# A change to a kernel

A Trainium2 kernel in raw Bass. Each change is traced through the code before it is run; then its result is given, and at the end why.

## The inputs

From the reference program:

~~~python
kernel_name = 'mk_adj_preln_d2_adj_r2_c246d4'
~~~

The reference program's inputs, by name, type and shape:

~~~text
x: float32 [32, 256, 512]
adj: float32 [256, 256]
L0_gnn_W_lang: float32 [512, 512]
L0_gnn_W_grav: float32 [512, 512]
L0_gnn_W_V: float32 [512, 512]
L0_gnn_W_O: float32 [512, 512]
L0_gnn_gate_logit: float32 []
L0_gnn_log_sigma: float32 []
L1_gnn_bias: float32 [512]
~~~

## The kernel

This version passes the check below. Parts that the changes do not touch are left out, as marked.

~~~python
from contextlib import ExitStack
import concourse.bass as bass
from concourse import mybir
F32 = mybir.dt.float32
F32R = mybir.dt.float32r
ALU = mybir.AluOpType
ACT = mybir.ActivationFunctionType
P = 128
LN_EPS = 1e-5
EPS = 1e-8
def adjacency_block(nc, x, adj, w_lang_t, w_grav_t, w_v, w_o_t, gate_logit, log_sigma, bias, out):
    B, N, D = x.shape
    DC = D // P
    NC = N // P
    GP = 2
    C = GP * NC
    PAIRS = B // GP
    assert (D, N) == (512, 256) and PAIRS % 2 == 0 and PAIRS >= 4 and DC == C == 4
    x_pairs = x.rearrange("(p g) (k r) d -> p r (g k) d", g=GP, r=P)
    out_pairs = out.rearrange("(p g) (k r) d -> p r (g k) d", g=GP, r=P)
    with ExitStack() as ctx:
        def sb(name, shape, dt=F32):
            return ctx.enter_context(nc.sbuf_tensor(name, shape, dt))
        def hi_lo(name, shape):
            return [sb(name + "_hi", shape, F32R), sb(name + "_lo", shape, F32R)]
        def sem(name):
            return ctx.enter_context(nc.semaphore(name))
        ring = [ctx.enter_context(nc.psum_tensor(f"ring{j}", [P, 512], F32)) for j in range(3)]
        rows = ctx.enter_context(nc.psum_tensor("rows", [P, GP, N], F32))
        gram = [[ctx.enter_context(nc.psum_tensor(f"gram{b}{k}", [P, 2, N], F32)) for k in range(NC)] for b in range(GP)]
        flat = lambda bank: bank[:].rearrange("p k n -> p (k n)")
        k_turned = [gram[b][0] for b in range(GP)]
        L, G = 0, 1
        PLACES = [(name, j) for name in ("yl_lo", "yg_lo", "x1_ready", "v_lo") for j in range(4)]
        TURNS_AND_OUTPUTS = [("hT_lo", 0), ("hT_lo", 1), ("out_ready", 0), ("hT_lo", 2), ("out_ready", 1), ("hT_lo", 3),
                             ("out_ready", 2), ("out_ready", 3)]
        H_TURNED = {0: (gram[0][0], 0), 1: (gram[0][1], 0), 3: (gram[1][0], 1)}
        PLACES += [place for place in TURNS_AND_OUTPUTS if place[0] != "hT_lo" or place[1] not in H_TURNED]
        assert len(PLACES) % 3 == 0
        def place_of(name, j):
            return PLACES.index((name, j))
        ident = sb("ident", [P, P])
        ones = sb("ones", [P, P])
        ones_r = sb("ones_r", [P, P], F32R)
# ... lines 45 to 54 left out
        x1 = sb("x1", [P, C, D])
# ... lines 56 to 60 left out
        kl = [kernels[:, b].rearrange("p (k n) -> p k n", k=NC) for b in range(GP)]
        kg = [kernels[:, GP + b].rearrange("p (k n) -> p k n", k=NC) for b in range(GP)]
        q_sb = sb("q_sb", [P, C, 2 * N])
        kT = [hi_lo(f"kT{b}", [P, NC, N]) for b in range(GP)]
        h1s = hi_lo("h1s", [P, C, D])
        sq_b = sb("sq_b", [P, GP, N])
        unused = adj_raw[:].rearrange("p k n -> p (k n)").bitcast(mybir.dt.bfloat16).rearrange("p (a c n) -> p a c n", a=2, c=C)
        inexact = kT[0][0][:].rearrange("p k n -> p (k n)")
        most_inexact, is_inexact = sb("most_inexact", [1, 1]), sb("is_inexact", [1, 1], mybir.dt.int32)
        def col(name, n=C, dt=F32):
            return sb("c_" + name, [P, n], dt)
# ... lines 72 to 75 left out
        nrm2, nrm2c, rn, sq = col("nrm2"), col("nrm2c"), col("rn"), col("sq")
# ... lines 77 to 83 left out
        names = """wait_carrier ld_x_0 ld_x_1 ld_x_2 ld_x_3 x_moved ld_adj ld_small ld_l_0 ld_l_1 ld_l_2 ld_l_3
# ... lines 85 to 88 left out
            c_wv_hi c_wv_lo c_wo_hi c_wo_lo mm_wvo c_vo_hi c_vo_lo c_vo_half
            stat0 var0 rstd0 norm0 h_ready mm_t hT_hi hT_lo
            mm_yl yl_hi yl_lo mm_yg yg_hi yg_lo mm_v v_hi v_lo
            mm_q q_copied mm_s dg_l dg_g nrm_c rn_ready mm_bcl kl_mask kl_sum
            mm_bcg sqb y_lin y_dist kg_exp kg_sum
            col_l col_g kg_scaled k_ready mm_kt kT_hi kT_lo
            mm_o x1_ready stat1 var1 rstd1 norm1 h1_f h1_hi h1_lo x1_bias mm_l out_ready""".split()
        S = {n: sem(n) for n in names}
        KIND = "lg"
        def after(eng, name, per, p, n):
            value = per * p + n
            if isinstance(value, int) and value <= 0:
                return
            eng.wait_ge(S[name], value)
        def standing_alone(eng):
            eng.sem_inc(S["wait_carrier"], 1)
        f = lambda t: t.bitcast(F32)
        def pairs(eng, one_pair, last_pair):
            one_pair(0, 0, first=True)
            later_pairs(eng, one_pair, last_pair)
# ... lines 109 to 111 left out
                one_pair(2 * turn + 2, 0)
            last_pair()
        def ring_bank(name, j):
            if name == "hT_lo" and j in H_TURNED:
                return flat(H_TURNED[j][0])
            return ring[place_of(name, j) % 3][:]
        GRAMS = [flat(gram[b][k]) for b in range(GP) for k in range(NC)]
        turned_bank = [GRAMS, [ring[0][:], ring[1][:], ring[2][:], flat(rows)]]
        low_banks = [(ring[0][:], ring[1][:]), (ring[2][:], flat(rows))]
        def low_place(kind, j):
            if j == 3:
                return low_banks[kind][0][:, 0:3 * P]
            return low_banks[kind][1][:, (j - 1) * P:(2 * j - 1) * P]
        LAST = PAIRS - 1
        LAST_BANKS = {
            ("x1_ready", 0): (flat(gram[0][1]), ("y_lin", GP, LAST, 1)),
            ("x1_ready", 1): (flat(gram[1][1]), ("y_lin", GP, LAST, 2)),
            ("x1_ready", 2): (flat(gram[0][0]), ("kT_lo", GP, LAST, 1)),
            ("x1_ready", 3): (flat(gram[1][0]), ("kT_lo", GP, LAST, 2)),
            ("out_ready", 0): (flat(rows), ("kl_sum", C, LAST, C)),
            ("out_ready", 1): (ring_bank("out_ready", 1), ("out_ready", C, LAST, 2)),
            ("out_ready", 2): (flat(gram[0][1]), ("x1_ready", C, LAST, 1)),
            ("out_ready", 3): (flat(gram[1][1]), ("x1_ready", C, LAST, 2)),
        }
        def is_last(q):
            return isinstance(q, int) and q == LAST
        def result_bank(name, j, q):
            return LAST_BANKS[name, j][0] if is_last(q) else ring_bank(name, j)
        def x1_of(q):
            return x_in[LAST % 2] if is_last(q) else x1
# ... lines 142 to 149 left out
        def _(sp):
            def load(p, par, c):
                sp.dma_start(x_in[par][:, c, :], x_pairs[p][:, c, :]).then_inc(S[f"ld_x_{c}"], 16)
            by_rows = lambda w: w.rearrange("(c r) e -> r c e", r=P)
            for j in range(DC):
                e = slice(j * P, (j + 1) * P)
                sp.dma_start(raw[L][:, :, e], by_rows(w_lang_t)[:, :, e]).then_inc(S[f"ld_l_{j}"], 16)
            for j in range(DC):
                e = slice(j * P, (j + 1) * P)
                sp.dma_start(raw[G][:, :, e], by_rows(w_grav_t)[:, :, e]).then_inc(S[f"ld_g_{j}"], 16)
            for c in range(C):
                load(0, 0, c)
            sp.dma_start(raw_v[:], by_rows(w_v)).then_inc(S["ld_wv"], 16)
            sp.dma_start(raw_o[:], by_rows(w_o_t)).then_inc(S["ld_wo"], 16)
            sp.dma_start(adj_raw[:], by_rows(adj)).then_inc(S["ld_adj"], 16)
            sp.wait_ge(S["c_wv_lo"], 1)
            for c in range(C):
                load(1, 1, c)
            def store(q, c):
                after(sp, "out_ready", C, q + 1, c + 1)
                sp.dma_start(out_pairs[q][:, c, :], x1_of(q)[:, c, :]).then_inc(S[f"st_out_{c}"], 16)
            def one_pair(p, par, first=False):
                if not first:
                    for c in range(C):
                        after(sp, "x_moved", C, p - 1, c + 1)
                        load(p + 1, 1 - par, c)
                    for c in range(C):
                        store(p - 1, c)
            def last_pair():
                for q in (LAST - 1, LAST):
                    for c in range(C):
                        store(q, c)
            pairs(sp, one_pair, last_pair)
            for c in range(C):
                sp.wait_ge(S[f"st_out_{c}"], 16 + 16 * PAIRS)
        @block.tensor
        def _(pe):
            def product(dst, lhs, rhs, terms, then=None, passes=((0, 0), (0, 1), (1, 0))):
                for t in range(terms):
                    for a, b in passes:
                        mm = pe.matmul(dst, lhs(a, t), rhs(b, t), start=(t == 0 and (a, b) == passes[0]),
                                       stop=(t == terms - 1 and (a, b) == passes[-1]))
                if then is not None:
                    mm.then_inc(S[then], 1)
            def bank(reader, j, p, prior=None):
                place = place_of(reader, j)
                name, j = PLACES[(place - 3) % len(PLACES)]
                ahead = {"hT_lo": 1, "x1_ready": -1}.get(name, 0)
                if prior is not None:
                    after(pe, *prior)
                else:
                    after(pe, name, 4, p + ahead - (place < 3), j + 1)
                return ring[place % 3][:]
            def turn_weights(kind):
                for j in range(DC):
                    pe.wait_ge(S[f"ld_{KIND[kind]}_{j}"], 16)
                    for c in range(DC):
                        mm = pe.transpose(turned_bank[kind][j][:, c * P:(c + 1) * P], raw[kind][:, c, j * P:(j + 1) * P], ident[:])
                    mm.then_inc(S["mm_wt_" + KIND[kind]], 1)
            def form_rows(kind):
                pe.wait_ge(S[f"wn_{KIND[kind]}_lo"], DC)
# ... lines 211 to 215 left out
            def form_low(kind):
                pe.wait_ge(S[f"a_{KIND[kind]}_hi"], DC)
                for j in range(1, DC):
                    for i in range(j):
                        mm = pe.transpose(low_place(kind, j)[:, i * P:(i + 1) * P],
                                          f(a_form[kind][0][:, i, j * P:(j + 1) * P]), ident[:])
                    mm.then_inc(S["mm_low_" + KIND[kind]], 1)
            def turn_h_chunk(p, j):
                if j == 0:
                    after(pe, "h_ready", C, p + 1, C)
                if j in H_TURNED:
                    dst, b = flat(H_TURNED[j][0]), H_TURNED[j][1]
                    after(pe, "kl_mask", GP, p, b + 1)
                    after(pe, "y_lin", GP, p, b + 1)
                else:
                    dst = bank("hT_lo", j, p)
                for c in range(C):
                    mm = pe.transpose(dst[:, c * P:(c + 1) * P], h[:, c, j * P:(j + 1) * P], ident[:])
                mm.then_inc(S["mm_t"], 1)
            def project_y(p, kind, js=range(DC)):
                for j in js:
                    name = f"y{KIND[kind]}_lo"
                    dst = bank(name, j, p)
                    if kind == L and j == 0:
                        after(pe, "v_lo", C, p - 1, C)
                    if kind == L and j == 2:
                        after(pe, "hT_lo", DC, p, 3)
                    a_hi, a_lo = a_form[kind]
                    for t in range(DC):
                        if kind == L and j == 0:
                            after(pe, "hT_hi", DC, p, t + 1)
                        pe.matmul(dst, a_hi[:, t, j * P:(j + 1) * P], hT[0][:, t, :], start=(t == 0), stop=False)
                    for t in range(j + 1):
                        mm = pe.matmul(dst, a_lo[:, t, j * P:(j + 1) * P], hT[0][:, t, :], start=False, stop=(t == j))
                    mm.then_inc(S[f"mm_y{KIND[kind]}"], 1)
            def project_v(p, js, first):
                for j in js:
                    dst = bank("v_lo", j, p, ("c_vo_lo", 0, 0, DC) if first and j < 3 else None)
                    product(dst, lambda a, t: hT[a][:, t, j * P:(j + 1) * P], lambda b, t: w_vo[b][:, t, :], DC, "mm_v",
                            ((0, 0), (0, 1), (1, 2)))
            def gram_products(p, b):
                after(pe, "yl_lo", DC, p, DC)
                after(pe, "yg_lo", DC, p, DC)
                after(pe, "hT_lo", DC, p, DC)
                after(pe, "kT_lo", GP, p - 1, b + 1)
                at = slice(b * N, (b + 1) * N)
                for k in range(NC):
                    c = NC * b + k
                    product(gram[b][k][:], lambda a, t: hT[a][:, t, c * P:(c + 1) * P], lambda a, t: y[a][:, :, t, at], DC, "mm_q")
            def mirror(p, b):
                after(pe, "q_copied", C, p, NC * (b + 1))
                for k in range(NC):
                    for kind in (G, L):
                        for j in range(NC):
                            at = kind * N + k * P
                            mm = pe.matmul(gram[b][k][:, kind, j * P:(j + 1) * P], q_sb[:, NC * b + j, at:at + P], ident[:],
                                           is_transpose=True, start=False, stop=True, skip_group_check=True)
                mm.then_inc(S["mm_s"], 1)
            def spread(column, done):
                for c in range(C):
                    b, k = divmod(c, NC)
                    mm = pe.transpose(rows[:, b, k * P:(k + 1) * P], column[:, c:c + 1].to_broadcast([P, P]), ident[:])
                mm.then_inc(S[done], 1)
            def spread_squares(p, first=False):
                if first:
                    pe.wait_ge(S["c_inexact"], 2)
                after(pe, "kl_sum", C, p - 1, C)
                after(pe, "dg_g", C, p, C)
                spread(sq, "mm_bcg")
            def spread_norms(p):
                after(pe, "sqb", 1, p, 1)
                after(pe, "rn_ready", 1, p, 1)
                spread(rn, "mm_bcl")
            def turn_k(q, bs=range(GP)):
                for b in bs:
                    after(pe, "k_ready", GP, q, b + 1)
                    if not is_last(q):
                        after(pe, "hT_lo", DC, q + 1, 4 if b else 1)
                    for m in range(NC):
                        for k in range(NC):
                            mm = pe.transpose(k_turned[b][:, m, k * P:(k + 1) * P], kl[b][:, k, m * P:(m + 1) * P], ident[:])
                    mm.then_inc(S["mm_kt"], 1)
            def free_bank(name, j, p):
                if is_last(p) and (name, j) == ("out_ready", 3):
                    return bank(name, j, p, ("v_lo", C, p, 3))
                if not is_last(p - 1):
                    return bank(name, j, p)
                dst, read = LAST_BANKS[name, j]
                after(pe, *read)
                return dst
            def attend(p, js=range(C)):
                for j in js:
                    b, k = divmod(j, NC)
                    dst = free_bank("x1_ready", j, p)
                    after(pe, "kT_lo", GP, p - 1, b + 1)
                    after(pe, "v_lo", C, p - 1, NC * (b + 1))
                    product(dst, lambda a, t: kT[b][a][:, t, k * P:(k + 1) * P], lambda a, t: v[a][:, NC * b + t, :], NC, "mm_o")
            def convolve(p, j, passes):
                b, m = divmod(j, NC)
                dst = free_bank("out_ready", j, p)
                after(pe, "h1_lo", C, p - 1, NC * (b + 1))
                product(dst, lambda a, t: adj2[a][:, t, m * P:(m + 1) * P], lambda a, t: h1s[a][:, NC * b + t, :], NC, "mm_l", passes)
            def one_pair(p, par, first=False, passes=None):
                project_y(p, L)
                if first:
                    pe.wait_ge(S["c_inexact"], 1)
                    pe.matmul(flat(rows), ones_r[:], inexact, start=True, stop=True).then_inc(S["mm_inexact"], 1)
                    pe.wait_ge(S["a_g_lo"], DC)
                    pe.wait_ge(S["a_g_twice"], DC - 1)
                    project_y(p, G)
                    pe.wait_ge(S["c_wv_lo"], 1)
                    pe.wait_ge(S["c_wo_lo"], 1)
                    for j in range(DC):
                        dst = bank("x1_ready", j, p, ("c_vo_lo", 0, 0, 1) if j == 3 else None)
                        product(dst, lambda a, t: wv_s[a][:, t, j * P:(j + 1) * P], lambda b, t: wo_s[b][:, t, :], DC, "mm_wvo")
                else:
                    project_y(p, G, (0, 1, 2))
                    turn_k(p - 1)
                    project_y(p, G, (3,))
                    attend(p)
                gram_products(p, 0)
                gram_products(p, 1)
                mirror(p, 0)
                if first:
                    pe.wait_ge(S["c_vo_half"], DC)
                project_v(p, (0,), first)
                mirror(p, 1)
                project_v(p, (1,), first)
                spread_squares(p, first)
                project_v(p, (2,), first)
                spread_norms(p)
                project_v(p, (3,), first)
                for name, j in TURNS_AND_OUTPUTS:
                    if name == "hT_lo":
                        turn_h_chunk(p, j)
                    elif not first:
                        convolve(p, j, passes)
            def last_pair(passes):
                project_y(LAST, L)
                project_y(LAST, G, (0, 1, 2))
                turn_k(LAST - 1)
                project_y(LAST, G, (3,))
                attend(LAST, (0,))
                gram_products(LAST, 0)
                attend(LAST, (1,))
                gram_products(LAST, 1)
                mirror(LAST, 0)
                attend(LAST, (2,))
                mirror(LAST, 1)
                attend(LAST, (3,))
                project_v(LAST, (0,), False)
                spread_squares(LAST)
                project_v(LAST, (1,), False)
                spread_norms(LAST)
                project_v(LAST, (2, 3), False)
                turn_k(LAST)
                convolve(LAST, 0, passes)
                attend(PAIRS, (0, 1))
                convolve(LAST, 1, passes)
                attend(PAIRS, (2, 3))
                convolve(LAST, 2, passes)
                convolve(LAST, 3, passes)
                for j in range(C):
                    convolve(PAIRS, j, passes)
# ... lines 380 to 397 left out
            def later(passes):
                later_pairs(pe, lambda p, par: one_pair(p, par, passes=passes), lambda: last_pair(passes))
# ... lines 400 to 406 left out
        def _(act):
            def round_hi(dst, src, done):
                act.activation(dst, src, ACT.Copy).then_inc(S[done], 1)
            def split_hi(p, made, place, dst, done, js=range(4)):
                for j in js:
                    after(act, made, 4, p, j + 1)
                    round_hi(dst[:, j, :], ring_bank(place, j), done)
            def split_y(p, kind, js):
                n = KIND[kind]
                split_hi(p, f"mm_y{n}", f"y{n}_lo", y[0][:, kind], f"y{n}_hi", js)
            def halve(p, made, bank, js=range(DC)):
                for j in js:
                    after(act, made, DC, p, j + 1)
                    act.activation(hT[0][:, j, :], bank(j), ACT.Copy, scale=0.5).then_inc(S["hT_hi"], 1)
            def normalise_h(p, par):
                after(act, "norm0", 1, p, 1)
                after(act, "mm_t", DC, p - 1, DC)
                if not (isinstance(p, int) and p < 2):
                    after(act, "h1_lo", C, p - 2, C)
                for c in range(C):
                    act.activation(h[:, c, :], x_in[par][:, c, :], ACT.Relu, bias=nm0[:, c:c + 1],
                                   scale=rs0[:, c:c + 1]).then_inc(S["h_ready"], 1)
# ... lines 429 to 436 left out
                        act.activation(h[:, c, :], x1_of(q)[:, c, :], ACT.Relu, **h1).then_inc(S["h1_f"], 1)
            def copy_q(p, cs):
                for c in cs:
                    after(act, "mm_q", C, p, c + 1)
                    act.activation(q_sb[:, c, :], GRAMS[c], ACT.Copy).then_inc(S["q_copied"], 1)
            def copy_sq_rows(p):
                after(act, "mm_bcg", 1, p, 1)
                act.activation(sq_b[:], rows[:], ACT.Copy).then_inc(S["sqb"], 1)
            def clamp_distance(q, b):
                after(act, "y_lin", GP, q, b + 1)
                for k in range(NC):
                    c = NC * b + k
                    act.activation(kg[b][:, k, :], kg[b][:, k, :], ACT.Relu, bias=sq[:, c:c + 1]).then_inc(S["y_dist"], 1)
            def gauss(q, b):
                after(act, "y_dist", C, q, NC * (b + 1))
                act.activation(kg[b][:], kg[b][:], ACT.Exp, scale=scal[:, NEG_INV:NEG_INV + 1]).then_inc(S["kg_exp"], 1)
            def scale_g(q, b):
                after(act, "col_g", 3 * GP, q, 3 * (b + 1))
                for k in range(NC):
                    c = NC * b + k
                    act.activation(kg[b][:, k, :], kg[b][:, k, :], ACT.Copy, scale=fac_g[:, c:c + 1]).then_inc(S["kg_scaled"], 1)
            def kernel_hi(q, bs=range(GP)):
                for b in bs:
                    after(act, "mm_kt", GP, q, b + 1)
                    round_hi(kT[b][0][:], k_turned[b][:], "kT_hi")
            def turned_weights_hi(kind):
                for j in range(DC):
                    act.wait_ge(S["mm_wt_" + KIND[kind]], j + 1)
                    round_hi(wn[kind][0][:, j, :], turned_bank[kind][j], f"wn_{KIND[kind]}_hi")
            def form_hi(kind, rows_of_a):
                for i in rows_of_a:
                    act.wait_ge(S["mm_a_" + KIND[kind]], i + 1)
                    round_hi(a_form[kind][0][:, i, i * P:D], GRAMS[i][:, i * P:D], f"a_{KIND[kind]}_hi")
# ... lines 470 to 498 left out
            def kernel_and_y(p):
                q = p - 1
                split_y(p, L, (0, 1))
                scale_g(q, 0)
                split_y(p, L, (2,))
                scale_g(q, 1)
                split_y(p, L, (3,))
                split_y(p, G, (0, 1, 2))
                kernel_hi(q)
                split_y(p, G, (3,))
            def one_pair(p, par, first=False):
                if first:
                    first_pair()
                else:
                    kernel_and_y(p)
                    copy_q(p, (0,))
                    normalise_h1(p - 1)
                    copy_q(p, (1, 2, 3))
                normalise_h(p + 1, 1 - par)
                split_hi(p, "mm_v", "v_lo", v[0], "v_hi", (0, 1))
                copy_sq_rows(p)
                clamp_distance(p, 0)
                clamp_distance(p, 1)
                split_hi(p, "mm_v", "v_lo", v[0], "v_hi", (2,))
                gauss(p, 0)
                gauss(p, 1)
                split_hi(p, "mm_v", "v_lo", v[0], "v_hi", (3,))
                halve(p + 1, "mm_t", lambda j: ring_bank("hT_lo", j))
            def last_pair():
                kernel_and_y(LAST)
                copy_q(LAST, range(C))
                split_hi(LAST, "mm_v", "v_lo", v[0], "v_hi", (0,))
                copy_sq_rows(LAST)
                for b in range(GP):
                    clamp_distance(LAST, b)
                    gauss(LAST, b)
                split_hi(LAST, "mm_v", "v_lo", v[0], "v_hi", (1,))
                normalise_h1(LAST - 1, (0,))
                scale_g(LAST, 0)
                split_hi(LAST, "mm_v", "v_lo", v[0], "v_hi", (2,))
                scale_g(LAST, 1)
                normalise_h1(LAST - 1, (1,))
                split_hi(LAST, "mm_v", "v_lo", v[0], "v_hi", (3,))
                kernel_hi(LAST)
                normalise_h1(LAST - 1, (2, 3))
                for b in range(GP):
                    normalise_h1(LAST, (NC * b, NC * b + 1), half=b)
            pairs(act, one_pair, last_pair)
        @block.vector
        def _(dve):
            def rest_lo(dst, src, hi, done):
                dve.tensor_tensor(dst, src, f(hi), ALU.subtract).then_inc(S[done], 1)
            def split_lo(p, made, place, dst, done, js=range(4)):
                for j in js:
                    after(dve, made, 4, p, j + 1)
                    rest_lo(dst[1][:, j, :], ring_bank(place, j), dst[0][:, j, :], done)
            def split_y(p, kind, js):
                n = KIND[kind]
                for j in js:
                    after(dve, f"y{n}_hi", DC, p, j + 1)
                    rest_lo(y[1][:, kind, j, :], ring_bank(f"y{n}_lo", j), y[0][:, kind, j, :], f"y{n}_lo")
# ... lines 560 to 564 left out
            def statistics(src, st, made, cs):
                for c in cs:
                    dve.bn_stats(st[:, c, :], src[:, c, :]).then_inc(S[made], 1)
# ... lines 568 to 581 left out
            def diagonals(p, b):
                after(dve, "mm_s", GP, p, b + 1)
                for kind, dst, scale, done in ((G, sq, 0.5, "dg_g"), (L, nrm2, 1.0, "dg_l")):
                    for k in range(NC):
                        c = NC * b + k
                        dve.tensor_tensor_reduce(unused[:, kind, c, :], gram[b][k][:, kind, k * P:(k + 1) * P], ident[:], scale, 0.0,
                                                 ALU.mult, ALU.add, dst[:, c:c + 1]).then_inc(S[done], 1)
            def mask_cosine(p, b):
                for k in range(NC):
                    ins = dve.scalar_tensor_tensor(out=kl[b][:, k, :], in0=gram[b][k][:, L, :], scalar=0.0, in1=mask[:, k, :],
                                                   op0=ALU.max, op1=ALU.mult)
                ins.then_inc(S["kl_mask"], 1)
            def sum_cosine(p):
                after(dve, "mm_bcl", 1, p, 1)
                for c in range(C):
                    b, k = divmod(c, NC)
                    after(dve, "kl_mask", GP, p, b + 1)
                    dve.tensor_tensor_reduce(kl[b][:, k, :], kl[b][:, k, :], rows[:, b, :], 1.0, 0.0,
                                             ALU.mult, ALU.add, sum_l[:, c:c + 1]).then_inc(S["kl_sum"], 1)
            def factor_l(p):
                n = 4
                after(dve, "kl_sum", C, p, C)
                dve.tensor_tensor(deg_l[:], rn[:], sum_l[:], ALU.mult).then_inc(S["col_l"], 1)
                after(dve, "col_l", n, p, 1)
                dve.tensor_scalar(degc_l[:], deg_l[:], EPS, None, ALU.max).then_inc(S["col_l"], 1)
                after(dve, "col_l", n, p, 2)
                dve.reciprocal(inv_l[:], degc_l[:]).then_inc(S["col_l"], 1)
                after(dve, "col_l", n, p, 3)
                dve.scalar_tensor_tensor(out=fac_l[:], in0=inv_l[:], scalar=scal[:, W_L:W_L + 1], in1=rn[:],
                                         op0=ALU.mult, op1=ALU.mult).then_inc(S["col_l"], 1)
            def distance(q, b):
                after(dve, "sqb", 1, q, 1)
                for k in range(NC):
                    ins = dve.scalar_tensor_tensor(out=kg[b][:, k, :], in0=gram[b][k][:, G, :], scalar=-1.0, in1=sq_b[:, b, :],
                                                   op0=ALU.mult, op1=ALU.add)
                ins.then_inc(S["y_lin"], 1)
            def sum_gauss(q, b):
                after(dve, "kg_exp", GP, q, b + 1)
                cs = slice(NC * b, NC * b + NC)
                for k in range(NC):
                    c = NC * b + k
                    dve.tensor_tensor_reduce(kg[b][:, k, :], kg[b][:, k, :], mask[:, k, :], 1.0, 0.0,
                                             ALU.mult, ALU.add, sum_g[:, c:c + 1]).then_inc(S["kg_sum"], 1)
                n = 3 * GP
                after(dve, "kg_sum", C, q, NC * (b + 1))
                dve.tensor_scalar(degc_g[:, cs], sum_g[:, cs], EPS, None, ALU.max).then_inc(S["col_g"], 1)
                after(dve, "col_g", n, q, 3 * b + 1)
                dve.reciprocal(inv_g[:, cs], degc_g[:, cs]).then_inc(S["col_g"], 1)
                after(dve, "col_g", n, q, 3 * b + 2)
                dve.tensor_scalar(fac_g[:, cs], inv_g[:, cs], scal[:, W_G:W_G + 1], None, ALU.mult).then_inc(S["col_g"], 1)
# ... lines 632 to 658 left out
            def finish(q, cs=range(C)):
                x1 = x1_of(q)
                for c in cs:
                    after(dve, "x1_bias", C, q, c + 1)
                    after(dve, "mm_l", C, q, c + 1)
                    dve.tensor_tensor(x1[:, c, :], x1[:, c, :], result_bank("out_ready", c, q), ALU.add).then_inc(S["out_ready"], 1)
            def square_adj():
                dve.wait_ge(S["ld_adj"], 16)
                squares = sq_b[:].rearrange("p b n -> p (b n)")
                dve.tensor_tensor(squares, adj_raw[:], adj_raw[:], ALU.mult).then_inc(S["c_adj2"], 1)
                dve.wait_ge(S["c_adj2"], 1)
                dve.tensor_copy(adj2[0][:], squares).then_inc(S["c_adj2"], 1)
                dve.wait_ge(S["c_adj2"], 2)
                rest_lo(adj2[1][:], squares, adj2[0][:], "c_adj2")
                dve.wait_ge(S["c_adj2"], 3)
                dve.tensor_scalar(inexact, f(adj2[1][:]).rearrange("p k n -> p (k n)"), 0.0, None, ALU.not_equal).then_inc(S["c_inexact"], 1)
            def scalars():
                s = lambda i: scal[:, i:i + 1]
                dve.wait_ge(S["c_exp"], 2)
                steps = [
                    lambda: dve.tensor_scalar(s(DEN), s(E_GATE), 1.0, None, ALU.add),
                    lambda: dve.reciprocal(s(W_L), s(DEN)),
                    lambda: dve.tensor_scalar(s(W_G), s(W_L), -1.0, 1.0, ALU.mult, ALU.add),
                    lambda: dve.scalar_tensor_tensor(out=s(TWO_S2), in0=s(SIGMA), scalar=2.0, in1=s(SIGMA), op0=ALU.mult, op1=ALU.mult),
                    lambda: dve.reciprocal(s(INV), s(TWO_S2)),
                    lambda: dve.tensor_scalar(s(NEG_INV), s(INV), -1.0, None, ALU.mult),
                ]
                for n, step in enumerate(steps):
                    step().then_inc(S["c_col"], 1)
                    dve.wait_ge(S["c_col"], n + 1)
# ... lines 689 to 701 left out
            dve.sem_inc(S["out_ready"], C)
# ... lines 703 to 716 left out
            def first_pair():
# ... lines 718 to 721 left out
                split_y(0, L, (2, 3))
                scalars()
                dve.wait_ge(S["mm_inexact"], 1)
                dve.tensor_reduce(most_inexact[:], rows[0:1].rearrange("p a n -> p (a n)"), mybir.AxisListType.X,
                                  ALU.max).then_inc(S["c_inexact"], 1)
                dve.wait_ge(S["c_inexact"], 2)
                dve.tensor_copy(is_inexact[:], most_inexact[:]).then_inc(S["c_inexact"], 1)
                dve.wait_ge(S["c_wo_hi"], 1)
                rest_lo(wo_s[1][:], raw_o[:], wo_s[0][:], "c_wo_lo")
# ... lines 731 to 738 left out
            def kernel_and_y(p):
                q = p - 1
                split_y(p, L, (0,))
                sum_gauss(q, 0)
                split_y(p, L, (1,))
                sum_gauss(q, 1)
                split_y(p, L, (2, 3))
                mix(q, 0)
                mix(q, 1)
                split_y(p, G, (0, 1, 2))
                kernel_lo(q)
                split_y(p, G, (3,))
            def one_pair(p, par, first=False):
                q = p - 1
                if first:
                    first_pair()
                else:
                    kernel_and_y(p)
                    residual(q)
                    mean_variance(q, st1, mv1, "stat1", "var1")
                    load_statistics(p + 1, 1 - par, range(C))
                    shift(q, mv1, rs1, nm1, "rstd1", "norm1")
                    mean_variance(p + 1, st0, mv0, "stat0", "var0")
                    split_h1(q, (0, 1))
                    shift(p + 1, mv0, rs0, nm0, "rstd0", "norm0")
                    split_h1(q, (2, 3))
                diagonals(p, 0)
                mask_cosine(p, 0)
                split_lo(p, "v_hi", "v_lo", v, "v_lo", (0,))
                diagonals(p, 1)
                mask_cosine(p, 1)
                split_lo(p, "v_hi", "v_lo", v, "v_lo", (1,))
                distance(p, 0)
                distance(p, 1)
                split_lo(p, "v_hi", "v_lo", v, "v_lo", (2,))
                sum_cosine(p)
                factor_l(p)
                split_lo(p, "v_hi", "v_lo", v, "v_lo", (3,))
                for name, j in TURNS_AND_OUTPUTS:
                    if name == "hT_lo":
                        twice_rest(p + 1, lambda j: ring_bank("hT_lo", j), (j,))
                    elif not first:
                        finish(q, (j,))
            def last_pair():
                before = LAST - 1
                v_lo = lambda j: split_lo(LAST, "v_hi", "v_lo", v, "v_lo", (j,))
                kernel_and_y(LAST)
                residual(before, (0, 1))
                diagonals(LAST, 0)
                mask_cosine(LAST, 0)
                residual(before, (2,))
                diagonals(LAST, 1)
                mask_cosine(LAST, 1)
                residual(before, (3,))
                mean_variance(before, st1, mv1, "stat1", "var1")
                v_lo(0)
                distance(LAST, 0)
                distance(LAST, 1)
                shift(before, mv1, rs1, nm1, "rstd1", "norm1")
                v_lo(1)
                sum_cosine(LAST)
                factor_l(LAST)
                sum_gauss(LAST, 0)
                v_lo(2)
                sum_gauss(LAST, 1)
                mix(LAST, 0)
                mix(LAST, 1)
                split_h1(before, (0, 1))
                v_lo(3)
                kernel_lo(LAST)
                residual(LAST, (0, 1))
                mean_variance(LAST, st1, mv1, "stat1", "var1", (0, 1))
                split_h1(before, (2, 3))
                shift(LAST, mv1, rs1, nm1, "rstd1", "norm1", (0, 1), 0)
                finish(before, (0,))
                residual(LAST, (2, 3))
                mean_variance(LAST, st1, mv1, "stat1", "var1", (2, 3))
                split_h1(LAST, (0,))
                finish(before, (1,))
                split_h1(LAST, (1,))
                finish(before, (2,))
                shift(LAST, mv1, rs1, nm1, "rstd1", "norm1", (2, 3), 1)
                affine_h1(dve, LAST, (2, 3), 1)
                split_h1(LAST, (2,))
                finish(before, (3,))
                split_h1(LAST, (3,))
                finish(LAST)
# ... lines 826 to 849 left out
                pool.tensor_scalar(nrm2c[:], nrm2[:], 2.0 * EPS * EPS, None, ALU.max).then_inc(S["nrm_c"], 1)
                after(pool, "nrm_c", 1, p, 1)
                after(pool, "col_l", 4, p - 1, 4)
                pool.tensor_tensor(rn[:], nrm2c[:], neg_half[:], ALU.pow).then_inc(S["rn_ready"], 1)
# ... lines 854 to 873 left out
            def one_pair(p, par, first=False):
                q = p - 1
                if not first:
                    move_x(q, 1 - par)
                    rstd(q, mv1, ve1, rs1, "var1", "rstd1")
                rstd_twice(p + 1)
                if not first:
                    affine_h1(pool, q)
                inverse_norms(p)
                if not first:
                    add_bias(q)
            def last_pair():
                before = LAST - 1
                move_x(before, 0)
                inverse_norms(LAST)
                rstd(before, mv1, ve1, rs1, "var1", "rstd1")
                affine_h1(pool, before)
                add_bias(before, (0, 1))
                rstd(LAST, mv1, ve1, rs1, "var1", "rstd1", (0, 1), half=0)
                add_bias(before, (2, 3))
                rstd(LAST, mv1, ve1, rs1, "var1", "rstd1", (2, 3), half=1)
                add_bias(LAST)
            pairs(pool, one_pair, last_pair)
def kernel(**inputs):
# ... lines 898 to 913 left out
    args = [nc.dram_tensor("in_" + name, a.shape, F32, kind="ExternalInput").ap() for name, a in arrays.items()]
    out = nc.dram_tensor("out", arrays["x"].shape, F32, kind="ExternalOutput").ap()
# ... lines 916 to 919 left out
~~~

## The check

Each version is built for the chip and then run in the instruction-level simulator with its race detector on. The run must end, and the outputs must be finite and agree with the reference within bounds. A version can fail by a data race, a semaphore race, a deadlock, NaN or inf, wrong values, a read of memory that it has not written, or a refusal by the build. The simulator fills memory that was never written with NaN and refuses most reads of bytes that still belong to an earlier tile.

## Change 1, to the kernel above

~~~diff
--- before.py
+++ after.py
@@ -25,8 +25,8 @@
             return [sb(name + "_hi", shape, F32R), sb(name + "_lo", shape, F32R)]
         def sem(name):
             return ctx.enter_context(nc.semaphore(name))
-        ring = [ctx.enter_context(nc.psum_tensor(f"ring{j}", [P, 512], F32)) for j in range(3)]
-        rows = ctx.enter_context(nc.psum_tensor("rows", [P, GP, N], F32))
+        RING = 4
+        ring = [ctx.enter_context(nc.psum_tensor(f"ring{j}", [P, 512], F32)) for j in range(RING)]
         gram = [[ctx.enter_context(nc.psum_tensor(f"gram{b}{k}", [P, 2, N], F32)) for k in range(NC)] for b in range(GP)]
         flat = lambda bank: bank[:].rearrange("p k n -> p (k n)")
         k_turned = [gram[b][0] for b in range(GP)]
@@ -34,9 +34,8 @@
         PLACES = [(name, j) for name in ("yl_lo", "yg_lo", "x1_ready", "v_lo") for j in range(4)]
         TURNS_AND_OUTPUTS = [("hT_lo", 0), ("hT_lo", 1), ("out_ready", 0), ("hT_lo", 2), ("out_ready", 1), ("hT_lo", 3),
                              ("out_ready", 2), ("out_ready", 3)]
-        H_TURNED = {0: (gram[0][0], 0), 1: (gram[0][1], 0), 3: (gram[1][0], 1)}
-        PLACES += [place for place in TURNS_AND_OUTPUTS if place[0] != "hT_lo" or place[1] not in H_TURNED]
-        assert len(PLACES) % 3 == 0
+        PLACES += TURNS_AND_OUTPUTS
+        assert len(PLACES) % RING == 0
         def place_of(name, j):
             return PLACES.index((name, j))
         ident = sb("ident", [P, P])
@@ -63,7 +62,12 @@
         q_sb = sb("q_sb", [P, C, 2 * N])
         kT = [hi_lo(f"kT{b}", [P, NC, N]) for b in range(GP)]
         h1s = hi_lo("h1s", [P, C, D])
-        sq_b = sb("sq_b", [P, GP, N])
+        sq_mem = nc.dram_tensor("sq_mem", [GP, P, NC], F32).ap()
+        rn_mem = nc.dram_tensor("rn_mem", [P, C], F32).ap()
+        sq_in = [q_sb[:, 0, b * N:(b + 1) * N] for b in range(GP)]
+        rn_in = q_sb[:, 1, :]
+        sq_row = [sq_in[b].rearrange("p (r k) -> p k r", k=NC) for b in range(GP)]
+        rn_row = [rn_in.rearrange("p (r c) -> p c r", c=C)[:, NC * b:NC * (b + 1), :] for b in range(GP)]
         unused = adj_raw[:].rearrange("p k n -> p (k n)").bitcast(mybir.dt.bfloat16).rearrange("p (a c n) -> p a c n", a=2, c=C)
         inexact = kT[0][0][:].rearrange("p k n -> p (k n)")
         most_inexact, is_inexact = sb("most_inexact", [1, 1]), sb("is_inexact", [1, 1], mybir.dt.int32)
@@ -89,8 +93,8 @@
             c_wv_hi c_wv_lo c_wo_hi c_wo_lo mm_wvo c_vo_hi c_vo_lo c_vo_half
             stat0 var0 rstd0 norm0 h_ready mm_t hT_hi hT_lo
             mm_yl yl_hi yl_lo mm_yg yg_hi yg_lo mm_v v_hi v_lo
-            mm_q q_copied mm_s dg_l dg_g nrm_c rn_ready mm_bcl kl_mask kl_sum
-            mm_bcg sqb y_lin y_dist kg_exp kg_sum
+            mm_q q_copied mm_s dg_l dg_g nrm_c rn_ready kl_mask kl_sum
+            put_sq ld_sq put_rn ld_rn y_lin y_dist kg_exp kg_sum
             col_l col_g kg_scaled k_ready mm_kt kT_hi kT_lo
             mm_o x1_ready stat1 var1 rstd1 norm1 h1_f h1_hi h1_lo x1_bias mm_l out_ready""".split()
         S = {n: sem(n) for n in names}
@@ -112,12 +116,10 @@
                 one_pair(2 * turn + 2, 0)
             last_pair()
         def ring_bank(name, j):
-            if name == "hT_lo" and j in H_TURNED:
-                return flat(H_TURNED[j][0])
-            return ring[place_of(name, j) % 3][:]
+            return ring[place_of(name, j) % RING][:]
         GRAMS = [flat(gram[b][k]) for b in range(GP) for k in range(NC)]
-        turned_bank = [GRAMS, [ring[0][:], ring[1][:], ring[2][:], flat(rows)]]
-        low_banks = [(ring[0][:], ring[1][:]), (ring[2][:], flat(rows))]
+        turned_bank = [GRAMS, [bank[:] for bank in ring]]
+        low_banks = [(ring[0][:], ring[1][:]), (ring[2][:], ring[3][:])]
         def low_place(kind, j):
             if j == 3:
                 return low_banks[kind][0][:, 0:3 * P]
@@ -128,7 +130,7 @@
             ("x1_ready", 1): (flat(gram[1][1]), ("y_lin", GP, LAST, 2)),
             ("x1_ready", 2): (flat(gram[0][0]), ("kT_lo", GP, LAST, 1)),
             ("x1_ready", 3): (flat(gram[1][0]), ("kT_lo", GP, LAST, 2)),
-            ("out_ready", 0): (flat(rows), ("kl_sum", C, LAST, C)),
+            ("out_ready", 0): (ring_bank("out_ready", 0), ("out_ready", C, LAST, 1)),
             ("out_ready", 1): (ring_bank("out_ready", 1), ("out_ready", C, LAST, 2)),
             ("out_ready", 2): (flat(gram[0][1]), ("x1_ready", C, LAST, 1)),
             ("out_ready", 3): (flat(gram[1][1]), ("x1_ready", C, LAST, 2)),
@@ -165,6 +167,21 @@
             sp.wait_ge(S["c_wv_lo"], 1)
             for c in range(C):
                 load(1, 1, c)
+            def spread_rows(p):
+                def put_squares(b):
+                    after(sp, "dg_g", C, p, NC * (b + 1))
+                    sp.dma_start(sq_mem[b], sq[:, NC * b:NC * (b + 1)]).then_inc(S["put_sq"], 16)
+                def bring_squares(b):
+                    after(sp, "put_sq", 16 * GP, p, 16 * (b + 1))
+                    sp.dma_start(sq_in[b], sq_mem[b].rearrange("r k -> (r k)").unsqueeze(0).broadcast_to([P, N])).then_inc(S["ld_sq"], 16)
+                put_squares(0)
+                bring_squares(0)
+                put_squares(1)
+                after(sp, "rn_ready", 1, p, 1)
+                sp.dma_start(rn_mem, rn[:]).then_inc(S["put_rn"], 16)
+                bring_squares(1)
+                after(sp, "put_rn", 16, p, 16)
+                sp.dma_start(rn_in, rn_mem.rearrange("r c -> (r c)").unsqueeze(0).broadcast_to([P, GP * N])).then_inc(S["ld_rn"], 16)
             def store(q, c):
                 after(sp, "out_ready", C, q + 1, c + 1)
                 sp.dma_start(out_pairs[q][:, c, :], x1_of(q)[:, c, :]).then_inc(S[f"st_out_{c}"], 16)
@@ -173,9 +190,12 @@
                     for c in range(C):
                         after(sp, "x_moved", C, p - 1, c + 1)
                         load(p + 1, 1 - par, c)
+                spread_rows(p)
+                if not first:
                     for c in range(C):
                         store(p - 1, c)
             def last_pair():
+                spread_rows(LAST)
                 for q in (LAST - 1, LAST):
                     for c in range(C):
                         store(q, c)
@@ -193,13 +213,13 @@
                     mm.then_inc(S[then], 1)
             def bank(reader, j, p, prior=None):
                 place = place_of(reader, j)
-                name, j = PLACES[(place - 3) % len(PLACES)]
+                name, j = PLACES[(place - RING) % len(PLACES)]
                 ahead = {"hT_lo": 1, "x1_ready": -1}.get(name, 0)
                 if prior is not None:
                     after(pe, *prior)
                 else:
-                    after(pe, name, 4, p + ahead - (place < 3), j + 1)
-                return ring[place % 3][:]
+                    after(pe, name, 4, p + ahead - (place < RING), j + 1)
+                return ring[place % RING][:]
             def turn_weights(kind):
                 for j in range(DC):
                     pe.wait_ge(S[f"ld_{KIND[kind]}_{j}"], 16)
@@ -223,12 +243,7 @@
             def turn_h_chunk(p, j):
                 if j == 0:
                     after(pe, "h_ready", C, p + 1, C)
-                if j in H_TURNED:
-                    dst, b = flat(H_TURNED[j][0]), H_TURNED[j][1]
-                    after(pe, "kl_mask", GP, p, b + 1)
-                    after(pe, "y_lin", GP, p, b + 1)
-                else:
-                    dst = bank("hT_lo", j, p)
+                dst = bank("hT_lo", j, p)
                 for c in range(C):
                     mm = pe.transpose(dst[:, c * P:(c + 1) * P], h[:, c, j * P:(j + 1) * P], ident[:])
                 mm.then_inc(S["mm_t"], 1)
@@ -238,8 +253,6 @@
                     dst = bank(name, j, p)
                     if kind == L and j == 0:
                         after(pe, "v_lo", C, p - 1, C)
-                    if kind == L and j == 2:
-                        after(pe, "hT_lo", DC, p, 3)
                     a_hi, a_lo = a_form[kind]
                     for t in range(DC):
                         if kind == L and j == 0:
@@ -271,33 +284,18 @@
                             mm = pe.matmul(gram[b][k][:, kind, j * P:(j + 1) * P], q_sb[:, NC * b + j, at:at + P], ident[:],
                                            is_transpose=True, start=False, stop=True, skip_group_check=True)
                 mm.then_inc(S["mm_s"], 1)
-            def spread(column, done):
-                for c in range(C):
-                    b, k = divmod(c, NC)
-                    mm = pe.transpose(rows[:, b, k * P:(k + 1) * P], column[:, c:c + 1].to_broadcast([P, P]), ident[:])
-                mm.then_inc(S[done], 1)
-            def spread_squares(p, first=False):
-                if first:
-                    pe.wait_ge(S["c_inexact"], 2)
-                after(pe, "kl_sum", C, p - 1, C)
-                after(pe, "dg_g", C, p, C)
-                spread(sq, "mm_bcg")
-            def spread_norms(p):
-                after(pe, "sqb", 1, p, 1)
-                after(pe, "rn_ready", 1, p, 1)
-                spread(rn, "mm_bcl")
             def turn_k(q, bs=range(GP)):
                 for b in bs:
                     after(pe, "k_ready", GP, q, b + 1)
-                    if not is_last(q):
-                        after(pe, "hT_lo", DC, q + 1, 4 if b else 1)
                     for m in range(NC):
                         for k in range(NC):
                             mm = pe.transpose(k_turned[b][:, m, k * P:(k + 1) * P], kl[b][:, k, m * P:(m + 1) * P], ident[:])
                     mm.then_inc(S["mm_kt"], 1)
             def free_bank(name, j, p):
                 if is_last(p) and (name, j) == ("out_ready", 3):
-                    return bank(name, j, p, ("v_lo", C, p, 3))
+                    return bank(name, j, p, ("v_lo", C, p, 4))
+                if is_last(p) and (name, j) == ("out_ready", 1):
+                    return bank(name, j, p, ("v_lo", C, p, 1))
                 if not is_last(p - 1):
                     return bank(name, j, p)
                 dst, read = LAST_BANKS[name, j]
@@ -319,7 +317,8 @@
                 project_y(p, L)
                 if first:
                     pe.wait_ge(S["c_inexact"], 1)
-                    pe.matmul(flat(rows), ones_r[:], inexact, start=True, stop=True).then_inc(S["mm_inexact"], 1)
+                    pe.wait_ge(S["hT_lo"], DC)
+                    pe.matmul(GRAMS[3], ones_r[:], inexact, start=True, stop=True).then_inc(S["mm_inexact"], 1)
                     pe.wait_ge(S["a_g_lo"], DC)
                     pe.wait_ge(S["a_g_twice"], DC - 1)
                     project_y(p, G)
@@ -334,6 +333,8 @@
                     project_y(p, G, (3,))
                     attend(p)
                 gram_products(p, 0)
+                if first:
+                    pe.wait_ge(S["c_inexact"], 2)
                 gram_products(p, 1)
                 mirror(p, 0)
                 if first:
@@ -341,9 +342,7 @@
                 project_v(p, (0,), first)
                 mirror(p, 1)
                 project_v(p, (1,), first)
-                spread_squares(p, first)
                 project_v(p, (2,), first)
-                spread_norms(p)
                 project_v(p, (3,), first)
                 for name, j in TURNS_AND_OUTPUTS:
                     if name == "hT_lo":
@@ -364,9 +363,7 @@
                 mirror(LAST, 1)
                 attend(LAST, (3,))
                 project_v(LAST, (0,), False)
-                spread_squares(LAST)
                 project_v(LAST, (1,), False)
-                spread_norms(LAST)
                 project_v(LAST, (2, 3), False)
                 turn_k(LAST)
                 convolve(LAST, 0, passes)
@@ -437,11 +434,11 @@
                         act.activation(h[:, c, :], x1_of(q)[:, c, :], ACT.Relu, **h1).then_inc(S["h1_f"], 1)
             def copy_q(p, cs):
                 for c in cs:
+                    if c == 0:
+                        after(act, "kl_sum", C, p - 1, C)
+                        after(act, "y_lin", GP, p - 1, GP)
                     after(act, "mm_q", C, p, c + 1)
                     act.activation(q_sb[:, c, :], GRAMS[c], ACT.Copy).then_inc(S["q_copied"], 1)
-            def copy_sq_rows(p):
-                after(act, "mm_bcg", 1, p, 1)
-                act.activation(sq_b[:], rows[:], ACT.Copy).then_inc(S["sqb"], 1)
             def clamp_distance(q, b):
                 after(act, "y_lin", GP, q, b + 1)
                 for k in range(NC):
@@ -516,7 +513,6 @@
                     copy_q(p, (1, 2, 3))
                 normalise_h(p + 1, 1 - par)
                 split_hi(p, "mm_v", "v_lo", v[0], "v_hi", (0, 1))
-                copy_sq_rows(p)
                 clamp_distance(p, 0)
                 clamp_distance(p, 1)
                 split_hi(p, "mm_v", "v_lo", v[0], "v_hi", (2,))
@@ -528,7 +524,6 @@
                 kernel_and_y(LAST)
                 copy_q(LAST, range(C))
                 split_hi(LAST, "mm_v", "v_lo", v[0], "v_hi", (0,))
-                copy_sq_rows(LAST)
                 for b in range(GP):
                     clamp_distance(LAST, b)
                     gauss(LAST, b)
@@ -586,17 +581,18 @@
                         c = NC * b + k
                         dve.tensor_tensor_reduce(unused[:, kind, c, :], gram[b][k][:, kind, k * P:(k + 1) * P], ident[:], scale, 0.0,
                                                  ALU.mult, ALU.add, dst[:, c:c + 1]).then_inc(S[done], 1)
+            by_chunk = lambda row: row.rearrange("p (k r) -> p k r", r=P)
             def mask_cosine(p, b):
                 for k in range(NC):
                     ins = dve.scalar_tensor_tensor(out=kl[b][:, k, :], in0=gram[b][k][:, L, :], scalar=0.0, in1=mask[:, k, :],
                                                    op0=ALU.max, op1=ALU.mult)
                 ins.then_inc(S["kl_mask"], 1)
             def sum_cosine(p):
-                after(dve, "mm_bcl", 1, p, 1)
+                after(dve, "ld_rn", 16, p, 16)
                 for c in range(C):
                     b, k = divmod(c, NC)
                     after(dve, "kl_mask", GP, p, b + 1)
-                    dve.tensor_tensor_reduce(kl[b][:, k, :], kl[b][:, k, :], rows[:, b, :], 1.0, 0.0,
+                    dve.tensor_tensor_reduce(by_chunk(kl[b][:, k, :]), by_chunk(kl[b][:, k, :]), rn_row[b], 1.0, 0.0,
                                              ALU.mult, ALU.add, sum_l[:, c:c + 1]).then_inc(S["kl_sum"], 1)
             def factor_l(p):
                 n = 4
@@ -610,9 +606,9 @@
                 dve.scalar_tensor_tensor(out=fac_l[:], in0=inv_l[:], scalar=scal[:, W_L:W_L + 1], in1=rn[:],
                                          op0=ALU.mult, op1=ALU.mult).then_inc(S["col_l"], 1)
             def distance(q, b):
-                after(dve, "sqb", 1, q, 1)
+                after(dve, "ld_sq", 16 * GP, q, 16 * (b + 1))
                 for k in range(NC):
-                    ins = dve.scalar_tensor_tensor(out=kg[b][:, k, :], in0=gram[b][k][:, G, :], scalar=-1.0, in1=sq_b[:, b, :],
+                    ins = dve.scalar_tensor_tensor(out=by_chunk(kg[b][:, k, :]), in0=by_chunk(gram[b][k][:, G, :]), scalar=-1.0, in1=sq_row[b],
                                                    op0=ALU.mult, op1=ALU.add)
                 ins.then_inc(S["y_lin"], 1)
             def sum_gauss(q, b):
@@ -664,7 +660,7 @@
                     dve.tensor_tensor(x1[:, c, :], x1[:, c, :], result_bank("out_ready", c, q), ALU.add).then_inc(S["out_ready"], 1)
             def square_adj():
                 dve.wait_ge(S["ld_adj"], 16)
-                squares = sq_b[:].rearrange("p b n -> p (b n)")
+                squares = x1[:, 0, :]
                 dve.tensor_tensor(squares, adj_raw[:], adj_raw[:], ALU.mult).then_inc(S["c_adj2"], 1)
                 dve.wait_ge(S["c_adj2"], 1)
                 dve.tensor_copy(adj2[0][:], squares).then_inc(S["c_adj2"], 1)
@@ -722,7 +718,7 @@
                 split_y(0, L, (2, 3))
                 scalars()
                 dve.wait_ge(S["mm_inexact"], 1)
-                dve.tensor_reduce(most_inexact[:], rows[0:1].rearrange("p a n -> p (a n)"), mybir.AxisListType.X,
+                dve.tensor_reduce(most_inexact[:], GRAMS[3][0:1], mybir.AxisListType.X,
                                   ALU.max).then_inc(S["c_inexact"], 1)
                 dve.wait_ge(S["c_inexact"], 2)
                 dve.tensor_copy(is_inexact[:], most_inexact[:]).then_inc(S["c_inexact"], 1)
@@ -767,8 +763,8 @@
                 split_lo(p, "v_hi", "v_lo", v, "v_lo", (0,))
                 diagonals(p, 1)
                 mask_cosine(p, 1)
+                distance(p, 0)
                 split_lo(p, "v_hi", "v_lo", v, "v_lo", (1,))
-                distance(p, 0)
                 distance(p, 1)
                 split_lo(p, "v_hi", "v_lo", v, "v_lo", (2,))
                 sum_cosine(p)
~~~

### Trace

1. The diff, in order.
- `rows` becomes a fourth ring bank (`RING = 4`). `H_TURNED` goes and `PLACES` grows to 24 entries.
- `sq_b` is replaced by DRAM `sq_mem`, `rn_mem` and by landing areas `sq_in` (`q_sb` chunk 0) and `rn_in` (`q_sb` chunk 1).
- `mm_bcl`, `mm_bcg`, `sqb` give way to `put_sq ld_sq put_rn ld_rn`.
- `turned_bank`, `low_banks` take ring 3. `LAST_BANKS["out_ready", 0]` becomes its ring bank, waiting on `out_ready`.
- SP gains `spread_rows`. PE loses the spreads and the waits on `hT_lo`, `kl_mask`, `y_lin`; the inexact product moves to `GRAMS[3]`.
- ACT: `copy_q` waits on `kl_sum` and `y_lin`; `copy_sq_rows` goes.
- DVE: row views, new waits, scratch in `x1`, and `distance(p, 0)` moved earlier.

2. Bank arithmetic. 16 + 8 = 24 places, and 24 % 4 = 0. Places 16 to 23 are hT0, hT1, out0, hT2, out1, hT3, out2, out3, in rings 0, 1, 2, 3, 0, 1, 2, 3. Total PSUM is 4 ring banks + 4 gram banks = 8, the whole memory.

3. Can pair 1 overwrite turned h, since the out places are skipped in pair 0? yl0 writes ring 0, last used by hT0. PE placed hT3 only after `hT_lo` >= 4 + 2, which covers hT0. yl1 waits for `hT_lo` >= 8, which covers hT2 before yl3 takes ring 3. Ring 2 last held v2, covered by `v_lo`. Closed for steady pairs.

4. First-pair banks. `wvo` chunk 3 writes ring 3 behind `c_vo_lo` >= 1, while yg3 used that bank before. Whether DVE finished yg3 before that increment is in omitted `first_pair` lines. The inexact product in `GRAMS[3]` likewise precedes PE's `a_g_lo` wait, behind `hT_lo` >= 4; its relation to the readers of the form is also omitted. Its later overwrite is closed by `pe.wait_ge(S["c_inexact"], 2)` before `gram_products(p, 1)`.

5. Borrowed `q_sb`. The load into chunk 0 follows `put_sq`, which follows `dg_g` >= 4p + 2, which follows `mm_s` >= 2p + 1. `mirror(p, 0)` reads chunks 0 and 1 and has finished then; `mirror(p, 1)` reads only 2 and 3. Chunk 1 is loaded still later. Next pair, `copy_q` c = 0 waits for `kl_sum` >= 4p + 4 and `y_lin` >= 2p + 2, the last readers of both areas. At p = 0 those waits have values 0 and vanish. Closed.

6. DRAM and columns. `sq_mem[b]` holds [r, k], flat index 2r + k; `"p (r k) -> p k r"` restores chunk order. `rn_mem` holds [r, c], and the slice 2b to 2b + 2 picks the batch. Shapes are [128, 2, 128] on all `by_chunk` operands. Each DRAM read waits for its full write count; rewriting in pair p + 1 sits behind `dg_g`, `mm_s`, `q_copied`, `y_lin` and so `ld_sq` of pair p. Values and reuse agree. The DVE has one PSUM tensor input in `distance`, which is allowed.

7. `put_sq` counts. Put 0 gives 16p-type value 32p + 16, and SP waits for exactly that in `bring_squares(0)` before issuing put 1. Hence only one put is in flight, and the next wait for 32p + 32 is unambiguous. `put_rn` and `ld_rn` carry one DMA per pair.

8. `ld_sq` counts. Both loads do `.then_inc(S["ld_sq"], 16)`, and DVE waits `after(dve, "ld_sq", 16 * GP, q, 16 * (b + 1))`: 16 then 32 in pair 0, 48 then 64 in pair 1. Is load 1 held until load 0 has landed? SP issues load 0, then waits on `dg_g` >= 4, issues put 1, waits on `rn_ready` >= 1, issues the rn put, waits on `put_sq` >= 32, and issues load 1. None of these reads `ld_sq`.
   Could an indirect path supply it? `dg_g` value 4 comes from `diagonals(p, 1)`, which stands before `mask_cosine(p, 1)` and `distance(p, 0)` on DVE. `rn_ready` is raised on Pool from `nrm2`; the printed lines take `nrm_c` and `col_l` of pair p - 1. The omitted head of `inverse_norms` cannot be read, but printed SP issues the rn load after load 1, `sum_cosine` waits for `ld_rn`, and nothing printed makes `rn_ready` depend on `distance`. So both loads can be in flight.
   "DMA: Bandwidth & Descriptors" in the Trainium skill states that a DMA's 16 increments come from engines finishing independently, and that two DMAs in flight on one semaphore can satisfy a wait before the first has landed; the same queue gives no completion order. DVE's wait for 16 in pair 0 can therefore be met by, say, 12 from load 0 and 4 from load 1, with part of `sq_in[0]` still old. The same happens at 48 in pair 1 and in the last pair. This is a wait that different increments can meet. The kernel's chunked loads use one semaphore per chunk (`ld_x_0` to `ld_x_3`, `ld_l_0` to `ld_l_3`).

9. Last pair. `convolve(LAST, 1)` takes ring 0 after v0, `convolve(LAST, 3)` ring 3 after v3: right. `convolve(LAST, 0)` and `convolve(LAST, 2)` both take ring 2, the second behind `out_ready` >= 4·LAST + 1.
   Then `convolve(PAIRS, 0)` takes `ring_bank("out_ready", 0)`, place 18, ring 2, behind `("out_ready", C, LAST, 1)`. Ring 2 then holds `convolve(LAST, 2)`, whose reader `finish(before, (2,))` raises the count to 4·LAST + 3. Does `h1_lo` help? It waits for 4·LAST + 2, raised by `split_h1(LAST, (1,))`, and `finish(before, (2,))` comes after that on DVE. The `kT_lo` and LAST_BANKS waits of `attend(PAIRS, ...)` are on `y_lin`, `kT_lo`, `v_lo`, all earlier. So PE can overwrite ring 2 under the DVE read: a second fault, a PSUM data race, at the end of the run.

10. Remaining: `square_adj` in `x1[:, 0, :]` stays on DVE with its `c_adj2` waits, and the SP order shows no printed cycle, since stores moved after `spread_rows` do not feed `diagonals` of the same pair on printed lines.

11. Weighing. Two faults stand. The shared `ld_sq` is met in pair 0 and in every later pair, while the ring 2 overwrite is reached only in the tail. The first is expected to be reported first, as a semaphore race; if the checker took the DMA increments as ordered, the PSUM race would remain.

Verdict before the run: it fails with a semaphore race (chance of passing: 4 in 100).

### Result

The version failed with a data race.

~~~text
PsumBankConflict: PSUM bank conflict (core 0): PE WRITE(ring2) and the earlier DVE READ(ring2) both use PSUM bank 2, partitions 0-31, and nothing orders them: the earlier instruction is DVE instruction #1668 and engine PE is only synchronized with DVE instructions through #1667.
Prior Instruction I-4027 : DVE TensorTensor wait:S[mm_l]>=59 out=[dt.float32@x1_set+1024:[[2048, 128], [1, 512]]] in=[dt.float32@x1_set+1024:[[2048, 128], [1, 512]], dt.float32@ring2_set:[[512, 128], [1, 512]]] op=AluOpType.add  update:S[out_ready]++1
Current Instruction I-1699 :  PE Matmult wait:S[h1_lo]>=62 out=[dt.float32@ring2_set:[[512, 128], [1, 512]]] in=[dt.float32r@h1s_hi_set:[[2048, 128], [1, 512]], dt.float32r@adj2_hi_set:[[512, 128], [1, 128]]] start_tensor_calc=True stop_tensor_calc=False tile_size=(128, 128) tile_position=(0, 0) 
~~~

## Trying a fix

Step 9 found it: `mm_l` >= 59 is `finish(before, (2,))`, DVE #1668; `h1_lo` >= 62 is `convolve(PAIRS, 0)`, synchronized through #1667. The changed `LAST_BANKS` entry must wait for count 3, not 1. Step 8's unordered `ld_sq` loads are mended too, by an SP wait.

~~~diff
--- before.py
+++ after.py
@@ -131,5 +131,5 @@
             ("x1_ready", 2): (flat(gram[0][0]), ("kT_lo", GP, LAST, 1)),
             ("x1_ready", 3): (flat(gram[1][0]), ("kT_lo", GP, LAST, 2)),
-            ("out_ready", 0): (ring_bank("out_ready", 0), ("out_ready", C, LAST, 1)),
+            ("out_ready", 0): (ring_bank("out_ready", 0), ("out_ready", C, LAST, 3)),
             ("out_ready", 1): (ring_bank("out_ready", 1), ("out_ready", C, LAST, 2)),
             ("out_ready", 2): (flat(gram[0][1]), ("x1_ready", C, LAST, 1)),
@@ -180,4 +180,5 @@
                 after(sp, "rn_ready", 1, p, 1)
                 sp.dma_start(rn_mem, rn[:]).then_inc(S["put_rn"], 16)
+                after(sp, "ld_sq", 16 * GP, p, 16)
                 bring_squares(1)
                 after(sp, "put_rn", 16, p, 16)
~~~

`out_ready` >= 63 comes from the very DVE read of ring 2 that was left unordered, and that read needs only the earlier `convolve(LAST, 2)`, so no cycle arises. Load 1's increments now follow those of load 0 that DVE counts; load 0 needs nothing later on SP. No bank, semaphore or byte is added. The remaining risk is a further fault in the tail, which the run had not reached; the printed waits there look complete. Chance of passing: 88 in 100.

The patched version passed the check.

The pass bears out the wait for count 3, which cures the overwrite of ring 2; it was not run on a chip. The pass does not prove a need for the added SP wait on `ld_sq`, which adds no order that the wait on `put_sq` did not already give. "Step 8's unordered `ld_sq` loads" is false: the wait for 32 on `put_sq` already held load 1 behind load 0. That the DVE read "needs only" `convolve(LAST, 2)` is too strong: `finish` also waits for `x1_bias`, which is raised in lines left out. That no cycle arises there rests on the pass.

## Why change 1 failed

The deciding rule is in the message and on the Trainium skill's PSUM page: a PE write and a DVE read of one bank and quadrant need an order between them. That page says an overlap raises `PSUM_COLLISION` and gives wrong data, so a chip could return wrong values (not run). Before the change this output had `rows` to itself in the tail, behind `kl_sum`, so no earlier tail output was still unread there.

The trace in hindsight. Step 9 found the exact pair, but step 11 ranked it behind step 8.

Step 8 is the false step. Step 11, which counts two faults, and the try took it over. Its remark on the SP chain, "None of these reads `ld_sq`", is true, but it looked for an indirect path only through `dg_g` and `rn_ready`, not through `put_sq`, and so concluded wrongly that both loads can be in flight.

SP issues load 0, then put 1, and waits `after(sp, "put_sq", 16 * GP, p, 16 * (b + 1))`, which is 32 in pair 0, before load 1. The slowest dimension of put 1 is 128 on both sides, so by the DMA page's rule it uses 16 engines. Each engine's increment is a strongly ordered write that lands after all earlier writes of that engine, across queues. On that account, load 0's data and increments land before load 1 is issued, and 16 cannot be a mixture (not run on a chip).

The failing run bears this out as far as the checker goes: it went through the earlier pairs to the tail with no objection to `ld_sq`. That alone settles nothing about the chip. The patched version adds a direct wait there, so its pass does not test the original order. The recounted numbers in steps 3, 7 and 9 hold.

To carry over. When a tail output moves from its own bank into a ring, list every tail write to that bank and wait for the reader of the latest one. Before calling two DMAs of one queue on one semaphore mixed, check whether a 16-engine DMA issued between them on that queue is waited for in full before the second is issued.
